# A change to a kernel

A Trainium2 kernel in raw Bass. Each change is traced through the code before it is run; then its result is given, and at the end why.

## The inputs

The reference program's inputs, by name, type and shape:

~~~text
x: float32 [8, 512, 512]
ctx_512: float32 [8, 64, 128]
L0_xattn_Wq: float32 [512, 512]
L0_xattn_Wkv_expand: float32 [1024, 128]
L0_xattn_Wout: float32 [512, 512]
L0_ffn_router_w: float32 [8, 512]
L0_ffn_wg: float32 [8, 512, 256]
L0_ffn_wu: float32 [8, 512, 256]
L0_ffn_wd: float32 [8, 256, 512]
L0_ffn_sg_w: float32 [512, 256]
L0_ffn_sg_b: float32 [256]
L0_ffn_su_w: float32 [512, 256]
L0_ffn_su_b: float32 [256]
L0_ffn_sd_w: float32 [256, 512]
L0_ffn_sd_b: float32 [512]
~~~

## The kernel

This version passes the check below. Parts that the changes do not touch are left out, as marked.

~~~python
import concourse.bass as bass
from concourse import mybir
from contextlib import ExitStack
F32 = mybir.dt.float32
F16 = mybir.dt.float16
I32 = mybir.dt.int32
U32 = mybir.dt.uint32
ALU = mybir.AluOpType
ACT = mybir.ActivationFunctionType
AX = mybir.AxisListType
P = 128
B, S, H = 8, 512, 512
NH, HD = 16, 32
SK, L = 64, 128
E, I = 8, 256
C = H // P
CI = I // P
PAIRS = NH // 2
HPC = P // HD
TPB = S // P
T = B * S // P
TOKENS = T * P
SLOTS = 2 * T + E - 1
VW = HD + 1
ROW = H + E
Y_RING = 4
ADD_BEHIND = 6
# ... lines 28 to 30 left out
ENTRIES = T + SLOTS
# ... lines 32 to 53 left out
VALUE_PAIRS = ((0, 6, 0), (3, 0, 2), (1, 2, 4), (2, 2, 6))
# ... lines 55 to 57 left out
def xattn_moe(nc, x, ctxT, wqT, wkT, wvT, woT, routerT, experts, shared, sh_b, sd_b, out):
    xn_dram = nc.dram_tensor("normed_tokens", [TOKENS, ROW], F32, kind="Internal").ap()
# ... lines 60 to 62 left out
    with stack:
        def sb(name, shape, dt=F32):
            return stack.enter_context(nc.sbuf_tensor(name, shape, dt))
        def sem(name):
            return stack.enter_context(nc.semaphore(name))
# ... lines 68 to 90 left out
        ident = sb("ident", [P, P])
# ... lines 92 to 109 left out
        x_in = sb("x_in", [P, 4, ROW])
        xn1 = sb("xn1", [P, H])
        xn1T = sb("xn1T", [P, 2, C, P], F16)
        qT = sb("qT", [P, 2, C, P], F16)
        probs = sb("probs", [P, NH, SK])
        probsT = sb("probsT", [P, 2, PAIRS, P], F16)
        attn = sb("attn", [P, NH, HD])
        attnT = sb("attnT", [P, 2, C, P], F16)
        xy = sb("xy", [P, 2, H])
        x1, base = xy[:, 0, :], xy[:, 1, :]
        xn2 = sb("xn2", [P, 2, ROW])
        xn2T = sb("xn2T", [P, 2, C, P], F16)
        silu_g = sb("silu_g", [P, I])
# ... lines 123 to 132 stand in the diff
        recip = sb("recip", [P, NH])
        head_max = sb("head_max", [P, NH])
        sums_out = hidT[:, 2:4, :, :, :].rearrange("p n v c q -> p (n v c q)")
# ... lines 136 to 143 left out
        xn2_flat = xn2[:, :, :].rearrange("p a h -> p (a h)")
        tri = xn1[:, 0:P]
        ones_pp = xn1[:, P:2 * P]
        iota_s = xn1[:, 2 * P:2 * P + SLOTS]
        iota_p16 = xn1[:, 3 * P:4 * P].bitcast(F16)[:, 0:P]
        iota_s16 = xn1[:, 3 * P:4 * P].bitcast(F16)[:, P:P + SLOTS]
# ... lines 150 to 158 left out
        SE = SLOTS * E
# ... lines 160 to 164 left out
        at_tabs = [tabs[:, n * SLOTS:(n + 1) * SLOTS] for n in range(4)]
        gate_scale_at, up_scale_at = at_tabs[0:2]
        gather_at, add_at = [a.bitcast(U32) for a in at_tabs[2:4]]
        expert_of = sb("expert_of", [1, SLOTS], I32)
        adds_before = sb("adds_before", [1, SLOTS - 1], I32)
        adds_before_f = sb("adds_before_f", [1, 2, SLOTS - 1])
        probsT_flat = probsT[:, :, :, :].rearrange("p v r q -> p (v r q)")
# ... lines 172 to 179 stand in the diff
        y_w_terms = sb("y_w_terms", [P, E])
        psum = stack.enter_context(nc.psum_tensor("psum", [P, 8, 512], F32))
        def bank(n, k=1):
            return psum[:, n:n + k, :].rearrange("p n w -> p (n w)")
        def flat(t4):
            return t4.rearrange("p c q -> p (c q)")
        waits_met = sem("waits_met")
        ctx_in, wq_in, wo_in, wsh_in, bias_in = [sem(n) for n in ("ctx_in", "wq_in", "wo_in", "wsh_in", "bias_in")]
        const_made, const_ready, kv_zeroed = sem("const_made"), sem("const_ready"), sem("kv_zeroed")
        mags_ready, mags_turned, diag_ready, mags_spread, maxima_read, scale_chain, scales_ready = [sem(n) for n in (
            "mags_ready", "mags_turned", "diag_ready", "mags_spread", "maxima_read", "scale_chain", "scales_ready")]
        wq_hi, wq_split, wo_split, wsh_split = [sem(n) for n in ("wq_hi", "wq_split", "wo_split", "wsh_split")]
        k_mm, k_hi, k_split, v_mm, v_hi, v_split, k_bd_ready, v_bd_ready = [sem(n) for n in (
            "k_mm", "k_hi", "k_split", "v_mm", "v_hi", "v_split", "k_bd_ready", "v_bd_ready")]
        expert_in, e_mags, e_mags_stored, e_mags_back, e_chain, e_scales_ready, piece_hi, piece_split = [
            sem(n) for n in ("expert_in", "e_mags", "e_mags_stored", "e_mags_back", "e_chain", "e_scales_ready",
                             "piece_hi", "piece_split")]
        xa_loaded = [sem(f"xa_loaded{i}") for i in range(2)]
        xr_loaded = [sem(f"xr_loaded{i}") for i in range(2)]
        ln_chain = [sem("ln1_chain"), sem("ln2_chain")]
        ln_var = [sem("ln1_var"), sem("ln2_var")]
        ln_eps = [sem("ln1_eps"), sem("ln2_eps")]
        ln_pow = [sem("ln1_pow"), sem("ln2_pow")]
        ln_rstd = [sem("ln1_rstd"), sem("ln2_rstd")]
        xn1_ready, xn1T_mm, xn1T_hi, xn1T_ready, q_mm, qT_hi, qT_ready = [sem(n) for n in (
            "xn1_ready", "xn1T_mm", "xn1T_hi", "xn1T_ready", "q_mm", "qT_hi", "qT_ready")]
        scores_mm, max_ready, shifted, probs_ready = [sem(n) for n in ("scores_mm", "max_ready", "shifted", "probs_ready")]
        probsT_mm, probsT_hi, probsT_ready, av_mm, recip_ready, attn_ready = [sem(n) for n in (
            "probsT_mm", "probsT_hi", "probsT_ready", "av_mm", "recip_ready", "attn_ready")]
        attnT_mm, attnT_hi, attnT_ready, proj_mm, x1_ready, x1b_ready = [sem(n) for n in (
            "attnT_mm", "attnT_hi", "attnT_ready", "proj_mm", "x1_ready", "x1b_ready")]
        xn2_ready, xn2_hi, xn2_parts, xn2_turned, xT_stored, router_mm, logits_ready, logits_stored, base_stored = [
            sem(n) for n in ("xn2_ready", "xn2_hi", "xn2_parts", "xn2_turned", "xT_stored", "router_mm",
                             "logits_ready", "logits_stored", "base_stored")]
        xn2_stored = [sem(f"xn2_stored{i}") for i in range(2)]
        terms_ready = sem("terms_ready")
        sums_ready, wq_scale_ready = sem("sums_ready"), sem("wq_scale_ready")
        route_const, route_chain, both_ready, rank_mm = [sem(n) for n in (
            "route_const", "route_chain", "both_ready", "rank_mm")]
        hot_ready, hot_used = sem("hot_ready"), sem("hot_used")
        gather_ready, add_ready, experts_ready, tables_ready = [sem(n) for n in (
            "gather_ready", "add_ready", "experts_ready", "tables_ready")]
        adds_ready, add_turn = sem("adds_ready"), sem("add_turn")
        y_added = [sem(f"y_added{i}") for i in range(2)]
        gathered = [sem(f"gathered{i}") for i in range(4)]
# ... lines 225 to 234 stand in the diff
            "down_mm", "y_w_made", "y_w_ready", "y_ready")]
        def live(tile):
            return not isinstance(tile, int) or 0 <= tile < T
        def wait(eng, semaphore, value):
            if not isinstance(value, int) or value > 0:
                eng.wait_ge(semaphore, value)
        def plain(eng):
            eng.sem_inc(waits_met, 1)
        def over_tiles(eng, step, entry):
            for b in range(3):
                for j in range(TPB):
                    step(b, j)
            with eng.Fori(3, B) as b:
                for j in range(TPB):
                    step(b, j)
            for tile in range(T, T + LAG):
                step(tile // TPB, tile % TPB)
                if tile > T:
                    entry(2 * (tile - T) - 2)
            for n in range(2 * LAG - 3, ENTRIES + 3):
                entry(n)
        def entry_amid(tile, entry):
            if isinstance(tile, int) and tile > T + 1:
                entry(2 * (tile - T) - 3)
        def elive(n):
# ... lines 260 to 265 stand in the diff
            return None if isinstance(e, int) and not 0 <= e < E else e
        def pieces_at(b, j):
            e = found(b - 3 if j == 0 else b - 2)
            return (None, ()) if e is None or j == 1 else (e, ((4, 5), None, (0, 1), (2, 3))[j])
        def raw_piece(e, k):
            return exp_raw[:, bass.ds(e * WE + k * PIECE, PIECE)]
        def split_piece(e, v, k):
            return w_exp[:, bass.ds(e, 1), v, k * PIECE:(k + 1) * PIECE].rearrange("p o w -> p (o w)")
# ... lines 274 to 287 left out
        def _(sp):
            def load_x(tile, j):
                wait(sp, xn1_ready, tile - 1)
                sp.dma_start(x_in[:, j % 2, 0:H], x[bass.ds(tile * P, P), :]).then_inc(xa_loaded[j % 2], 16)
            def load_again(tile, j):
                wait(sp, x1_ready, tile - 1)
                sp.dma_start(x_in[:, 2 + j % 2, 0:H], x[bass.ds(tile * P, P), :]).then_inc(xr_loaded[j % 2], 16)
# ... lines 295 to 308 left out
            def step(b, j):
                tile = TPB * b + j
                t3, t5, t6 = tile - 3, tile - 5, tile - 6
# ... lines 312 to 319 left out
                if live(t6):
                    sp.wait_ge(xn2_turned, 16 * (t6 + 1))
                    sp.dma_start(xT_dram[bass.ds(t6 * P, P), :], xn2T[:, :, :, :].rearrange("p v c q -> p (v c q)")
                                 ).then_inc(xT_stored, 16)
                if live(t5):
                    sp.wait_ge(x1b_ready, t5 + 1)
                    sp.dma_start(out[bass.ds(t5 * P, P), :], base).then_inc(base_stored, 16)
# ... lines 327 to 333 left out
                if j >= 2 and e is not None:
                    load_expert(e, j - 2)
                if j == 0 and found(b - 1) is not None:
                    load_expert(b - 1, 2)
                if j == 3 and found(b - 1) is not None:
                    to_dram(b - 1)
# ... lines 340 to 353 stand in the diff
                    sp.wait_ge(logits_ready, t6 + 1)
                    sp.dma_start(xn_dram[bass.ds(t6 * P, P), H:ROW],
                                 logits[:, bass.ds(t6, 1), :].rearrange("p o e -> p (o e)")).then_inc(logits_stored, 16)
            def load_shared(n):
                if n >= 4:
                    sp.wait_ge(up_mm, n - 3)
# ... lines 360 to 362 left out
                sp.dma_start(xgT[n % 4].rearrange("p v c q -> p (v c q)"), xT_dram[n * P:(n + 1) * P, :]
# ... lines 364 to 366 left out
                    sp.wait_ge(y_stored[n % Y_RING], 16 * (n // Y_RING))
                sp.wait_ge(base_stored, 16 * (n + 1))
                sp.dma_start(y[:, n % Y_RING, :], out[n * P:(n + 1) * P, :]).then_inc(base_back[n % Y_RING], 16)
# ... lines 370 to 376 stand in the diff
                    load_base(n - 1)
                if n + 3 < T:
# ... lines 379 to 391 left out
            for b in range(3):
                for j in range(TPB):
                    step(b, j)
            with sp.Fori(3, B - 1) as b:
                for j in range(TPB):
                    step(b, j)
            for j in range(TPB):
                step(B - 1, j)
            for tile in range(T, T + LAG):
                step(tile // TPB, tile % TPB)
# ... lines 402 to 405 left out
                if tile > T + 2:
                    entry(2 * (tile - T) - 4)
# ... lines 408 to 429 stand in the diff
            pool.memset(too_late[:, :], 0.0).then_inc(const_made, 1)
            pool.memset(minus_half[:, :], -0.5).then_inc(const_made, 1)
            pool.wait_ge(const_made, 3)
            pool.affine_select(out=ident[:, :], in_=ident[:, :], compare_op=ALU.not_equal, fill=1.0, base=0,
                               pattern=[[-1, P]], channel_multiplier=1).then_inc(const_ready, 1)
            pool.wait_ge(const_ready, 1)
            pool.tensor_copy(ident16[:, :], ident[:, :]).then_inc(const_ready, 1)
# ... lines 437 to 445 left out
            def inv_std(which, tile):
                pool.wait_ge(ln_var[which], tile + 1)
                wait(pool, (xn1_ready, xn2_ready)[which], tile)
# ... lines 449 to 458 left out
            def low_piece(e, k):
                pool.wait_ge(piece_hi, 2 * (e * PIECES + k + 1))
                plain(pool)
                pool.tensor_tensor(split_piece(e, 1, k), piece[:, :], split_piece(e, 0, k),
                                   ALU.subtract).then_inc(piece_split, 1)
            def low_weights(dst, scaled, start, size, done):
                pool.tensor_tensor(dst[:, 1, start:start + size], scaled[:, start:start + size],
                                   dst[:, 0, start:start + size], ALU.subtract).then_inc(done, 1)
# ... lines 467 to 481 left out
            def batch_keys(b):
                for h in range(HPC):
                    rows = slice(HD * h, HD * h + HD)
                    plain(pool)
                    pool.tensor_copy(k_bd[rows, :, :, h, :], k_all[rows, :, :, bass.ds(b * SK, SK)]).then_inc(k_bd_ready, 1)
# ... lines 487 to 495 left out
            def step(b, j):
                tile = TPB * b + j
                t2, t3, t4, t5, t6 = [tile - n for n in range(2, 7)]
# ... lines 499 to 509 left out
                if live(t5):
                    pool.wait_ge(xn2_hi, t5 + 1)
# ... lines 512 to 514 left out
                    pool.tensor_tensor(xn2p[:, 1, :], xn2[:, (j + 1) % 2, 0:H], xn2p[:, 0, :],
                                       ALU.subtract).then_inc(xn2_parts, 1)
                if pieces:
                    low_piece(e, pieces[0])
                if j == 1 and live(t2 + 1):
# ... lines 520 to 523 left out
                    if live(t5):
                        pool.wait_ge(xn2_parts, t5 + 1)
# ... lines 526 to 540 left out
            for b in range(3):
                for j in range(TPB):
                    step(b, j)
            with pool.Fori(3, B) as b:
                for j in range(TPB):
                    step(b, j)
            for tile in range(T, T + LAG):
                step(tile // TPB, tile % TPB)
# ... lines 549 to 554 stand in the diff
            pool.affine_select(out=tri, in_=tri, compare_op=ALU.is_ge, fill=0.0, base=-1,
                               pattern=[[1, P]], channel_multiplier=-1).then_inc(route_const, 1)
            def iota(dst, pattern, base_value, per_partition):
# ... lines 558 to 562 left out
            iota(iota_s, [[1, SLOTS]], 0, 0)
            iota(iota_s16, [[1, SLOTS]], 0, 0)
            iota(iota_e, [[1, E]], 0, 0)
            iota(token_no.rearrange("p (h t) -> p h t", h=2), [[0, 2], [P, T // 2]], 1, 1)
            iota(adds_before_f[:, 0, :], [[16, (SLOTS - 1) // 2], [0, 2]], 0, 0)
            for k in range(PIECES):
                low_piece(E - 1, k)
            pool.wait_ge(gather_ready, 1)
            for i in range(2):
                pool.wait_ge(xn2_stored[i], 16 * T // 2)
# ... lines 573 to 578 stand in the diff
            def add(t):
                pool.wait_ge(y_ready, T + t + 1)
                wait(pool, y_added[t % 2], 16 * (t // 2))
# ... lines 582 to 584 left out
                pool.indirect_dma_start(out, bass.IndirectOffsetOnAxis(add_at[:, t:t + 1], 0),
                                        y[:, t % Y_RING, :], None, bounds_check=TOKENS - 1, oob_is_err=False,
                                        compute_op=ALU.add).then_inc(y_added[t % 2], 16)
            for t in range(SLOTS + ADD_BEHIND):
                if t < SLOTS:
                    gather(t)
                if t == ADD_BEHIND:
# ... lines 592 to 594 left out
                if t >= ADD_BEHIND:
                    add(t - ADD_BEHIND)
            for i in range(2):
                pool.wait_ge(y_added[i], 16 * ((SLOTS + 1 - i) // 2))
        @block.scalar
        def _(act):
            def copy(dst, src, scale, done):
                act.activation(dst, src, ACT.Copy, scale=scale).then_inc(done, 1)
# ... lines 603 to 651 left out
            def high_piece(e, k):
                which = 0 if k < GU // PIECE else 1
                esc_now = esc[:, bass.ds(e, 1), which]
                act.wait_ge(e_scales_ready, e + 1)
# ... lines 656 to 658 left out
                copy(piece[:, :], raw_piece(e, k), esc_now, piece_hi)
            def step(b, j):
                tile = TPB * b + j
                t1, t2, t3, t4, t5, t6 = [tile - n for n in range(1, 7)]
                e, pieces = pieces_at(b, j)
                if live(t2):
                    act.wait_ge(q_mm, t2 + 1)
                    copy(flat(qT[:, 0, :, :]), bank(5), Q_DOWN, qT_hi)
                if isinstance(t2, int) and t2 in (1, 2):
                    high_values(t2 + 1)
                if live(t4):
                    act.wait_ge(attnT_mm, t4 + 1)
                    copy(flat(attnT[:, 0, :, :]), bank(4), 1.0, attnT_hi)
                if live(t3):
                    for n in range(2):
                        act.wait_ge(probsT_mm, 2 * t3 + n + 1)
                        copy(probsT_flat[:, 4 * P * n:4 * P * n + 4 * P], bank(n), P_UP, probsT_hi)
                if live(t1) and not (isinstance(t1, int) and t1 == 0):
# ... lines 677 to 688 stand in the diff
                if live(tile):
                    act.wait_ge(ln_rstd[0], tile + 1)
                    act.activation(xn1[:, :], x_in[:, j % 2, 0:H], ACT.Identity, bias=rstd[:, 0, 2:3],
                                   scale=rstd[:, 0, 1:2]).then_inc(xn1_ready, 1)
                if isinstance(tile, int):
                    more_weights(tile)
                if live(t6):
                    act.wait_ge(router_mm, t6 + 1)
                    wait(act, logits_ready, t6 - 1)
                    copy(logit_terms[:, j % 2, :], psum[:, 6, 0:2 * E], sc[:, S_R:S_R + 1], terms_ready)
# ... lines 699 to 702 left out
                if measured is not None and j == 1:
                    expert_sums(measured, 0)
                    expert_sums(measured, 1)
                if live(t2):
                    act.wait_ge(shifted, t2 + 1)
                    act.activation(probs[:, :, :], probs[:, :, :], ACT.Exp, scale=sc[:, S_EXP:S_EXP + 1]).then_inc(probs_ready, 1)
# ... lines 709 to 713 left out
                if measured is not None and j == 2:
# ... lines 715 to 720 left out
            def hot_tokens(quad):
                act.wait_ge(hot_at_ready, quad + 1)
                for i in range(4):
                    tok = 4 * quad + i
                    copy(hot_hi[quad % 2][:, :, i, :], hot_hi[quad % 2][:, :, i, :], token_no[:, tok:tok + 1], hot_hi_ready)
# ... lines 726 to 743 stand in the diff
                        act.wait_ge(gate_mm, m + 1)
                        for o in range(CI):
                            ins = act.activation(silu_g[:, o * P:(o + 1) * P], psum[:, GATE_BANK[m % 2], o * P:(o + 1) * P],
                                                 ACT.Silu, bias=sh_bias[:, o:o + 1], scale=sc[:, S_GU:S_GU + 1])
                        ins.then_inc(silu_ready, 1)
                        act.wait_ge(hid_ready, m + 1)
                        wait(act, down_mm, m - 3)
                        copy(flat(hidT[:, m % 4, 0, :, :]), hid[:, :], sc[:, S_HID:S_HID + 1], hidT_hi)
                        if HOT_AT <= n < HOT_AT + QUADS:
                            hot_tokens(n - HOT_AT)
                        if ROUTE_AT <= n < ROUTE_AT + PIECES:
                            high_piece(E - 1, n - ROUTE_AT)
# ... lines 756 to 763 stand in the diff
        def _(dve):
            links = [0]
            def link(ins):
# ... lines 767 to 771 left out
            def largest(group):
# ... lines 773 to 775 left out
                link(dve.tensor_reduce(mag_max[0:n, group - 1:group], psum[0:n, MAG_BANK[group - 1], 0:P], AX.X, ALU.max))
                dve.tensor_scalar(mag_diag[0:n, group - 1, 0:n], ident[0:n, 0:n], mag_max[0:n, group - 1:group], None,
# ... lines 778 to 792 left out
            def low(dst, src, scale, high, done):
                dve.scalar_tensor_tensor(dst, src, scale, high, ALU.mult, ALU.subtract).then_inc(done, 1)
# ... lines 795 to 867 left out
            def expert_scales(e, n):
# ... lines 869 to 890 left out
                if n == 6:
                    dve.tensor_scalar(esc[:, bass.ds(e, 1), :].rearrange("p o n -> p (o n)"), i2, W_UP, None, ALU.mult
                                      ).then_inc(e_scales_ready, 1)
            def step(b, j):
# ... lines 895 to 899 left out
                if live(tile):
                    dve.wait_ge(xa_loaded[j % 2], 16 * (TPB // 2 * b + j // 2 + 1))
# ... lines 902 to 909 left out
                if live(t4):
                    dve.wait_ge(attnT_hi, t4 + 1)
                    dve.tensor_tensor(flat(attnT[:, 1, :, :]), bank(4), flat(attnT[:, 0, :, :]),
                                      ALU.subtract).then_inc(attnT_ready, 1)
# ... lines 914 to 934 left out
                if live(t2):
                    dve.wait_ge(max_ready, t2 + 1)
                    dve.tensor_tensor(probs[:, :, :], scores, head_max[:, :, None].to_broadcast([P, NH, SK]),
                                      ALU.subtract).then_inc(shifted, 1)
# ... lines 939 to 945 left out
                if live(t4):
                    dve.wait_ge(proj_mm, t4 + 1)
                    dve.wait_ge(xr_loaded[j % 2], 16 * (TPB // 2 * b + j // 2 - 1))
                    wait(dve, x1b_ready, t4)
                    wait(dve, xn2_ready, t4)
# ... lines 951 to 1077 left out
            def route_scale(n):
                if n == 0:
                    for i in range(2):
                        dve.wait_ge(xn2_stored[i], 16 * T // 2)
# ... lines 1082 to 1085 left out
            def route_turns():
# ... lines 1087 to 1090 left out
                dve.tensor_copy(adds_before[:, :], adds_before_f[:, 1, :]).then_inc(adds_ready, 1)
# ... lines 1092 to 1115 left out
                    route_scale(1)
                if n == HOT_AT + QUADS + 5:
                    route_turns()
# ... lines 1119 to 1136 stand in the diff
                    dve.wait_ge(gathered[tm % 4], 16 * (tm // 4 + 1))
                    wait(dve, y_w_ready, tm)
                    dve.scalar_tensor_tensor(y_w_terms[:, :], x_in[:, tm % 4, H:ROW], 1.0, y_scale_at[:, tm, :],
                                             ALU.mult, ALU.mult).then_inc(y_w_made, 1)
                    dve.wait_ge(y_w_made, tm + 1)
                    dve.wait_ge(y_ready, m - 3)
                    dve.tensor_reduce(y_w[:, tm % 4, :], y_w_terms[:, :], AX.X, ALU.add).then_inc(y_w_ready, 1)
                if elive(m):
                    dve.wait_ge(silu_ready, m + 1)
                    dve.wait_ge(up_mm, m + 1)
                    if tm is None:
                        wait(dve, hidT_ready, m)
                        up = psum[:, UP_BANK[m % 2], 0:I]
                        for o in range(CI):
                            here = slice(o * P, (o + 1) * P)
                            ins = dve.scalar_tensor_tensor(hid[:, here], up[:, here], sh_bias[:, CI + o:CI + o + 1],
                                                           silu_g[:, here], ALU.add, ALU.mult)
                        ins.then_inc(hid_ready, 1)
                        route(n)
# ... lines 1156 to 1165 stand in the diff
                    k, tk = kd, ranked(kd)
                    dve.wait_ge(down_mm, k + 1)
                    if tk is None:
                        dve.wait_ge(base_back[k % Y_RING], 16 * (k // Y_RING + 1))
                        dve.scalar_tensor_tensor(y[:, k % Y_RING, :], bank(DOWN_BANK[k % 2]), col(sc, S_BASE),
                                                 y[:, k % Y_RING, :], ALU.mult, ALU.add).then_inc(y_ready, 1)
                    else:
                        if tk < Y_RING:
                            dve.wait_ge(y_stored[k % Y_RING], 16 * (k // Y_RING))
                        else:
                            dve.wait_ge(y_added[tk % 2], 16 * (tk // 2 - 1))
                        dve.tensor_scalar(y[:, k % Y_RING, :], bank(DOWN_BANK[k % 2]), y_w[:, tk % 4, :], None, ALU.mult
# ... lines 1178 to 1181 left out
        def _(pe):
            def transposes(dst, src, n, done):
                for c in range(n):
                    last = pe.transpose(dst[:, c * P:(c + 1) * P], src[:, c * P:(c + 1) * P], ident[:, :])
                last.then_inc(done, 1)
            PASSES = ((0, 0), (0, 1), (1, 0))
            def product(dst, lhsT, rhs, n, done=None):
                for c in range(n):
                    for a, z in PASSES:
                        last = pe.matmul(dst, lhsT(a, c), rhs(z, c), start=(c == 0 and a == z == 0),
                                         stop=(c == n - 1 and a == 1))
                if done is not None:
                    last.then_inc(done, 1)
            def chunks(t4):
                return lambda v, c: t4[:, v, c, :]
            def columns(w, width, first=0):
                return lambda v, c: w[:, v, first + c * width:first + (c + 1) * width]
            def turn_magnitudes(group):
# ... lines 1200 to 1204 left out
                pe.transpose(psum[0:z - a, MAG_BANK[group - 1], 0:P], mags[:, a:z], ident[:, :]).then_inc(mags_turned, 1)
# ... lines 1206 to 1211 left out
            def values(n):
                for i in range(2):
                    last = pe.matmul(bank(value_banks(n)[i]), ctx_sb[:, 2 * VALUE_PAIRS[n][0] + i, :, :].rearrange(
                        "p d k -> p (d k)"), wv_sb, start=True, stop=True)
                last.then_inc(v_mm, 1)
            def first_products():
                pe.wait_ge(ctx_in, 4 * 16)
                for c in range(C):
# ... lines 1220 to 1222 left out
                    last = pe.matmul(psum[:, c, :].rearrange("p (b k) -> p b k", b=B), wk_sb[:, c * P:(c + 1) * P],
                                     ctx_sb[:, :, 0, :], start=True, stop=True)
                last.then_inc(k_mm, 1)
# ... lines 1226 to 1235 left out
            def turned(dst, xT, weights, n, done):
                for o in range(n):
                    for c in range(C):
                        for a, z in PASSES:
                            last = pe.matmul(dst[:, o * P:(o + 1) * P], weights(a, c, o), xT[:, z, c, :],
                                             start=(c == 0 and a == z == 0), stop=(c == C - 1 and a == 1))
                last.then_inc(done, 1)
            def step(b, j):
                tile = TPB * b + j
                t1, t2, t3, t4, t5, t6 = [tile - n for n in range(1, 7)]
# ... lines 1246 to 1280 left out
                if live(t2):
# ... lines 1282 to 1287 left out
                    for c in range(C):
                        dst = psum[:, 2 + c // 2, (c % 2) * 2 * P:(c % 2) * 2 * P + 2 * P]
                        for a, z in PASSES:
                            last = pe.matmul(dst, qT[:, a, c, :], k_bd[:, z, c, :, :].rearrange("p h k -> p (h k)"),
                                             start=(a == z == 0 and (j != 2 or c % 2 == 0)), stop=(a == 1 and j != 2))
                        if j == 2 and c % 2 == 1:
                            last = pe.matmul(bank(2 + c // 2).rearrange("p (h k) -> p h k", k=SK), ident16[:, :],
                                             too_late[:, None, :].to_broadcast([P, 2 * HPC, SK]), start=False, stop=True)
                    last.then_inc(scores_mm, 1)
                if isinstance(b, int) and (b, j) == (1, 1):
                    turn_magnitudes(3)
                if live(t6):
# ... lines 1300 to 1304 left out
                    for c in range(C):
                        for a in ((0, 1), (1, 0))[c == C - 1]:
                            if a == 0:
                                last = pe.matmul(psum[:, 6, 0:2 * E].rearrange("p (v e) -> p v e", v=2), xn2T[:, 0, c, :],
                                                 both_parts[:, c, :, :], start=(c == 0), stop=(c == C - 1))
                            else:
                                last = pe.matmul(psum[:, 6, 0:E], xn2T[:, 1, c, :], w_r[:, 0, c * E:(c + 1) * E],
                                                 start=False, stop=False)
                    last.then_inc(router_mm, 1)
# ... lines 1314 to 1320 left out
                if live(t3):
# ... lines 1322 to 1324 left out
                    for r in range(PAIRS):
                        dst = psum[:, r // 4, (r % 4) * 2 * VW:(r % 4 + 1) * 2 * VW]
                        for a, z in PASSES:
                            last = pe.matmul(dst, probsT[:, a, r, :], v_bd[:, z, r, :, :].rearrange("p h w -> p (h w)"),
                                             start=(a == z == 0), stop=(a == 1))
                    last.then_inc(av_mm, 1)
# ... lines 1331 to 1333 left out
            def rank():
# ... lines 1335 to 1338 left out
                pe.matmul(psum[:, RANK_BANK, TE:2 * TE], ones_pp, both, start=True, stop=True).then_inc(rank_mm, 1)
            def hot(quad):
# ... lines 1341 to 1343 left out
                for k in range(2):
                    for i in range(4):
                        last = pe.matmul(psum[:, HOT_BANK, half * SLOTS:(half + 1) * SLOTS], hot_lo[:, n, k, i, :],
                                         hot_hi[n][:, k, i, :], start=(quad % (QUADS // 2) == k == i == 0),
                                         stop=(quad % (QUADS // 2) == QUADS // 2 - 1 and (k, i) == (1, 3)))
                last.then_inc(hot_used, 1)
# ... lines 1350 to 1352 left out
            def expert_part(e, v, first, size):
                return w_exp[:, bass.ds(e, 1), v, first:first + size].rearrange("p o w -> p (o w)")
            def entry(n):
                m, k = n - 1, n - 2
                t, tm, tk = ranked(n), ranked(m), ranked(k)
                if n == ROUTE_AT + 4:
                    rank()
# ... lines 1360 to 1368 stand in the diff
                        if m == 0:
                            pe.wait_ge(wsh_split, 7)
                            pe.wait_ge(shifted, T)
                        pe.wait_ge(shared_in[m % 4], 16 * (m // 4 + 1))
                        turned(bank(GATE_BANK[m % 2]), xgT[m % 4],
                               lambda v, c, o: w_sh[:, v, c * 2 * I + o * P:c * 2 * I + (o + 1) * P], CI, gate_mm)
# ... lines 1375 to 1397 stand in the diff
                    if tk is None:
# ... lines 1399 to 1405 stand in the diff
                        pe.wait_ge(experts_ready, 1)
                        pe.wait_ge(piece_split, E * PIECES)
# ... lines 1408 to 1441 left out
~~~

## The check

Each version is built for the chip and then run in the instruction-level simulator with its race detector on. The run must end, and the outputs must be finite and agree with the reference within bounds. A version can fail by a data race, a semaphore race, a deadlock, NaN or inf, wrong values, a read of memory that it has not written, or a refusal by the build. The simulator fills memory that was never written with NaN and refuses most reads of bytes that still belong to an earlier tile.

## Change 1, to the kernel above

~~~diff
--- before.py
+++ after.py
@@ -123,10 +123,10 @@
         hid = sb("hid", [P, I])
         hidT = sb("hidT", [P, 4, 2, CI, P], F16)
         xn2p = sb("xn2p", [P, 2, H], F16)
-        hid_parts = xn2p[:, :, :].rearrange("p r (v i) -> p r v i", v=2)
         tabs = sb("tabs", [P, 4 * SLOTS])
         piece = sb("piece", [P, PIECE])
         mag_rows = sb("mag_rows", [P, P * 3])
+        ident_h = mag_rows[:, :].bitcast(F16)[:, 0:P]
         stats = sb("stats", [P, 2, 6])
         moments = sb("moments", [P, 2, 2])
         rstd = sb("rstd", [P, 2, 3])
@@ -172,8 +172,7 @@
         xgT = [a.rearrange("p (v c q) -> p v c q", v=2, c=C) for a in (
             xn1T[:, :, :, :].rearrange("p v c q -> p (v c q)"), qT[:, :, :, :].rearrange("p v c q -> p (v c q)"),
             probsT_flat[:, 0:8 * P], probsT_flat[:, 8 * P:16 * P])]
-        GATE_BANK, UP_BANK, DOWN_BANK, XG_BANK, RANK_BANK, HOT_BANK, LAST_BANK = (5, 7), (2, 3), (0, 1), (4, 6), 4, 6, 4
-        GU_BANK, HT_BANK = GATE_BANK, UP_BANK
+        GATE_BANK, UP_BANK, DOWN_BANK, XG_BANK, RANK_BANK, HOT_BANK = (5, 7), (2, 3), (0, 1), (4, 6), 4, 6
         y = w_q[:, :, :].rearrange("p v w -> p (v w)").bitcast(F32).rearrange("p (r w) -> p r w", r=Y_RING)
         attn_flat = attn[:, :, :].rearrange("p h d -> p (h d)")
         y_w = sb("y_w", [P, 4, 1])
@@ -225,10 +224,10 @@
         shared_in = [sem(f"shared_in{i}") for i in range(4)]
         base_back = [sem(f"base_back{i}") for i in range(Y_RING)]
         y_stored = [sem(f"y_stored{i}") for i in range(Y_RING)]
-        xg_mm, xgT_hi, xgT_ready, gate_mm, up_mm, silu_ready, hid_ready, hidT_hi, hidT_ready = [
-            sem(n) for n in ("xg_mm", "xgT_hi", "xgT_ready", "gate_mm", "up_mm", "silu_ready", "hid_ready", "hidT_hi", "hidT_ready")]
-        last_mm, last_hi, last_ready = sem("last_mm"), sem("last_hi"), sem("last_ready")
-        parts_hi, parts_ready, hid_turned = sem("parts_hi"), sem("parts_ready"), [sem(f"hid_turned{i}") for i in range(4)]
+        ident_h_made = sem("ident_h_made")
+        xg_mm, xgT_ready, gate_mm, up_mm, silu_ready, hid_ready, hidT_hi, hidT_ready = [
+            sem(n) for n in ("xg_mm", "xgT_ready", "gate_mm", "up_mm", "silu_ready", "hid_ready", "hidT_hi", "hidT_ready")]
+        x_turned = [sem(f"x_turned{i}") for i in range(4)]
         wo_scaled, wsh_scaled = sem("wo_scaled"), sem("wsh_scaled")
         hot_at_ready, hot_hi_ready = sem("hot_at_ready"), sem("hot_hi_ready")
         down_mm, y_w_made, y_w_ready, y_ready = [sem(n) for n in (
@@ -260,6 +259,10 @@
             return 0 <= n < ENTRIES
         def down_at(n):
             return n - 3 if elive(n - 3) else None
+        def gathered_parts(t, v):
+            return x_in[:, t % 4, 0:H].bitcast(F16)[:, v * H:(v + 1) * H]
+        def xg_turned(t):
+            return bank(XG_BANK[t % 2]).bitcast(F16)[:, 0:H]
         def ranked(n):
             return n - T if T <= n < ENTRIES else None
         def found(e):
@@ -340,14 +343,12 @@
                 if isinstance(tile, int) and tile == T + 1:
                     load_shared(1)
                 if live(t5):
-                    sp.wait_ge(xn2_ready, t5 + 1)
-                    sp.dma_start(xn_dram[bass.ds(t5 * P, P), 0:H], xn2[:, (j + 1) % 2, 0:H]
-                                 ).then_inc(xn2_stored[(j + 1) % 2], 16)
-                if live(t5):
                     sp.wait_ge(xn2_parts, t5 + 1)
                     wait(sp, router_mm, t5)
                     wait(sp, xT_stored, 16 * t5)
                     plain(sp)
+                    sp.dma_start(xn_dram[bass.ds(t5 * P, P), 0:H], xn2p[:, :, :].rearrange("p v h -> p (v h)").bitcast(F32)
+                                 ).then_inc(xn2_stored[(j + 1) % 2], 16)
                     sp.dma_start_transpose(xn2T[:, :, :, :].rearrange("p v c q -> p (v c) q"),
                                            xn2p[:, :, :].rearrange("p v h -> p (v h)")).then_inc(xn2_turned, 16)
                 if live(t6):
@@ -370,7 +371,13 @@
             def store_shared(n):
                 sp.wait_ge(y_ready, n + 1)
                 sp.dma_start(out[n * P:(n + 1) * P, :], y[:, n % Y_RING, :]).then_inc(y_stored[n % Y_RING], 16)
+            def turn_x(t):
+                sp.wait_ge(gathered[t % 4], 16 * (t // 4 + 1))
+                sp.wait_ge(up_mm, T + t - 3)
+                sp.dma_start_transpose(xgT[t % 4][:, 0, :, :], gathered_parts(t, 0)).then_inc(x_turned[t % 4], 16)
             def entry(n):
+                if n >= T - 1:
+                    turn_x(n - T + 1)
                 if 0 <= n - 4 < T:
                     store_shared(n - 4)
                 if 0 <= n - 1 < T:
@@ -408,22 +415,17 @@
                     entry(2 * (tile - T) - 3)
             for n in range(2 * LAG - 4, T + 4):
                 entry(n)
-            sp.wait_ge(adds_ready, 1)
-            def turn_hid(t):
-                sp.wait_ge(parts_ready, t + 1)
-                wait(sp, down_mm, T + t - 3)
-                sp.dma_start_transpose(hidT[:, t % 4, :, :, :].rearrange("p v c q -> p (v c) q"),
-                                       hid_parts[:, t % 2, :, :].rearrange("p v i -> p (v i)")
-                                       ).then_inc(hid_turned[t % 4], 16)
             def pass_turn(t):
+                if t == 3:
+                    sp.wait_ge(adds_ready, 1)
                 before_t = sp.value_load(adds_before[0:1, t - 1:t], min_val=16, max_val=16 * SLOTS)
                 sp.wait_ge(y_added[(t - 1) % 2], before_t)
                 sp.sem_inc(add_turn, 1)
-            for t in range(SLOTS + 1):
-                if t < SLOTS - 1:
-                    turn_hid(t)
-                if t >= 4:
-                    pass_turn(t - 1)
+            for t in range(5, SLOTS + ADD_BEHIND):
+                if t - ADD_BEHIND >= 3:
+                    pass_turn(t - ADD_BEHIND)
+                if t < SLOTS:
+                    turn_x(t)
         @block.gpsimd
         def _(pool):
             pool.memset(ident[:, :], 0.0).then_inc(const_made, 1)
@@ -549,6 +551,8 @@
             pool.wait_ge(av_mm, T)
             pool.wait_ge(xn1T_mm, T)
             pool.wait_ge(x1_ready, T)
+            pool.wait_ge(e_scales_ready, E)
+            pool.tensor_copy(ident_h, ident[:, :]).then_inc(ident_h_made, 1)
             pool.memset(tri, 1.0).then_inc(route_const, 1)
             pool.memset(ones_pp, 1.0).then_inc(route_const, 1)
             pool.wait_ge(route_const, 1)
@@ -573,6 +577,9 @@
             pool.wait_ge(logits_stored, 16 * T)
             def gather(t):
                 wait(pool, y_w_ready, t - 3)
+                wait(pool, xg_mm, t - 3)
+                if t >= 4:
+                    pool.wait_ge(x_turned[t % 4], 16 * (t // 4))
                 pool.indirect_dma_start(x_in[:, t % 4, :], None, xn_dram,
                                         bass.IndirectOffsetOnAxis(gather_at[:, t:t + 1], 0)
                                         ).then_inc(gathered[t % 4], 16)
@@ -677,12 +684,13 @@
                     turn_first(t1)
                 if live(t5):
                     act.wait_ge(ln_rstd[1], t5 + 1)
-                    wait(act, xn2_stored[(j + 1) % 2], 16 * (TPB // 2 * b + (j - 5) // 2))
+                    wait(act, xn2_parts, t5 - 1)
                     act.activation(xn2[:, (j + 1) % 2, 0:H], x1, ACT.Identity, bias=rstd[:, 1, 2:3],
                                    scale=rstd[:, 1, 1:2]).then_inc(xn2_ready, 1)
                 if live(t5):
                     act.wait_ge(xn2_ready, t5 + 1)
                     wait(act, xn2_turned, 16 * t5)
+                    wait(act, xn2_stored[j % 2], 16 * (TPB // 2 * b + j // 2 - 2))
                     copy(xn2p[:, 0, :], xn2[:, (j + 1) % 2, 0:H], 1.0, xn2_hi)
                 if isinstance(t2, int) and t2 == 0:
                     high_values(1)
@@ -726,18 +734,13 @@
             def entry(n):
                 m, k = n - 1, n - 2
                 t, tm, tk = ranked(n), ranked(m), ranked(k)
-                if tk == SLOTS - 1:
-                    act.wait_ge(last_mm, 1)
-                    act.wait_ge(down_mm, T + tk - 3)
-                    copy(flat(hidT[:, tk % 4, 0, :, :]), bank(LAST_BANK)[:, 0:I], 1.0, last_hi)
-                elif tk is not None:
+                if tk is not None:
                     act.wait_ge(hid_ready, k + 1)
-                    if tk >= 2:
-                        act.wait_ge(hid_turned[(tk - 2) % 4], 16 * ((tk - 2) // 4 + 1))
-                    copy(hid_parts[:, tk % 2, 0, :], hid[:, :], 1.0, parts_hi)
+                    act.wait_ge(down_mm, k - 3)
+                    copy(flat(hidT[:, k % 4, 0, :, :]), hid[:, :], 1.0, hidT_hi)
                 if t is not None:
                     act.wait_ge(xg_mm, t + 1)
-                    copy(flat(xgT[n % 4][:, 0, :, :]), bank(XG_BANK[t % 2]), 1.0, xgT_hi)
+                    copy(flat(xgT[n % 4][:, 1, :, :]), xg_turned(t), 1.0, xgT_ready)
                 if elive(m):
                     wait(act, hid_ready, m)
                     if tm is None:
@@ -756,8 +759,8 @@
                     else:
                         if tm == 0:
                             act.wait_ge(tables_ready, 1)
-                        act.wait_ge(up_mm, m + 1)
-                        act.activation(silu_g[:, :], psum[:, GU_BANK[m % 2], 0:I], ACT.Silu, scale=gate_scale_at[:, tm:tm + 1]
+                        act.wait_ge(gate_mm, m + 1)
+                        act.activation(silu_g[:, :], psum[:, GATE_BANK[m % 2], 0:I], ACT.Silu, scale=gate_scale_at[:, tm:tm + 1]
                                        ).then_inc(silu_ready, 1)
             over_tiles(act, step, entry)
         @block.vector
@@ -1119,18 +1122,10 @@
             def entry(n):
                 m, k = n - 1, n - 2
                 t, tm, tk = ranked(n), ranked(m), ranked(k)
-                if tk == SLOTS - 1:
-                    dve.wait_ge(last_hi, 1)
-                    dve.tensor_tensor(flat(hidT[:, tk % 4, 1, :, :]), bank(LAST_BANK)[:, 0:I], flat(hidT[:, tk % 4, 0, :, :]),
-                                      ALU.subtract).then_inc(last_ready, 1)
-                elif tk is not None:
-                    dve.wait_ge(parts_hi, tk + 1)
-                    dve.tensor_tensor(hid_parts[:, tk % 2, 1, :], hid[:, :], hid_parts[:, tk % 2, 0, :], ALU.subtract
-                                      ).then_inc(parts_ready, 1)
-                if t is not None:
-                    dve.wait_ge(xgT_hi, t + 1)
-                    dve.tensor_tensor(flat(xgT[n % 4][:, 1, :, :]), bank(XG_BANK[t % 2]), flat(xgT[n % 4][:, 0, :, :]),
-                                      ALU.subtract).then_inc(xgT_ready, 1)
+                if tk is not None:
+                    dve.wait_ge(hidT_hi, k + 1)
+                    dve.tensor_tensor(flat(hidT[:, k % 4, 1, :, :]), hid[:, :], flat(hidT[:, k % 4, 0, :, :]), ALU.subtract
+                                      ).then_inc(hidT_ready, 1)
                 if tm is not None:
                     if tm == 0:
                         dve.wait_ge(tables_ready, 1)
@@ -1156,10 +1151,8 @@
                         dve.wait_ge(hidT_hi, m + 1)
                         low(flat(hidT[:, m % 4, 1, :, :]), hid[:, :], col(sc, S_HID), flat(hidT[:, m % 4, 0, :, :]), hidT_ready)
                     else:
-                        if tm == 0:
-                            dve.wait_ge(hidT_ready, m)
-                        wait(dve, parts_ready, tm)
-                        dve.scalar_tensor_tensor(hid[:, :], psum[:, GU_BANK[m % 2], I:2 * I], up_scale_at[:, tm:tm + 1],
+                        dve.wait_ge(hidT_ready, m)
+                        dve.scalar_tensor_tensor(hid[:, :], psum[:, UP_BANK[m % 2], 0:I], up_scale_at[:, tm:tm + 1],
                                                  silu_g[:, :], ALU.mult, ALU.mult).then_inc(hid_ready, 1)
                 kd = down_at(n)
                 if kd is not None:
@@ -1360,9 +1353,14 @@
                 if HOT_AT + 2 <= n < HOT_AT + 2 + QUADS:
                     hot(n - HOT_AT - 2)
                 if t is not None:
+                    if t == 0:
+                        pe.wait_ge(ident_h_made, 1)
                     pe.wait_ge(gathered[t % 4], 16 * (t // 4 + 1))
                     wait(pe, xgT_ready, t - 1)
-                    transposes(bank(XG_BANK[t % 2]), x_in[:, t % 4, :], C, xg_mm)
+                    for c in range(C):
+                        last = pe.transpose(xg_turned(t)[:, c * P:(c + 1) * P], gathered_parts(t, 1)[:, c * P:(c + 1) * P],
+                                            ident_h)
+                    last.then_inc(xg_mm, 1)
                 if elive(m):
                     wait(pe, hid_ready, m - 1)
                     if tm is None:
@@ -1375,23 +1373,17 @@
                         turned(bank(UP_BANK[m % 2]), xgT[m % 4],
                                lambda v, c, o: w_sh[:, v, c * 2 * I + I + o * P:c * 2 * I + I + (o + 1) * P], CI, up_mm)
                     else:
+                        pe.wait_ge(x_turned[tm % 4], 16 * (tm // 4 + 1))
                         pe.wait_ge(xgT_ready, tm + 1)
                         e = expert_now[tm % 4]
-                        product(bank(GU_BANK[m % 2]), chunks(xgT[m % 4]),
-                                lambda v, c: expert_part(e, v, c * 2 * I, 2 * I), C, up_mm)
-                if n == ENTRIES + 1:
-                    pe.wait_ge(hid_ready, ENTRIES)
-                    pe.wait_ge(xgT_ready, SLOTS)
-                    transposes(bank(LAST_BANK), hid, CI, last_mm)
+                        turned(bank(GATE_BANK[m % 2]), xgT[m % 4],
+                               lambda v, c, o: expert_part(e, v, c * 2 * I + o * P, P), CI, gate_mm)
+                        turned(bank(UP_BANK[m % 2]), xgT[m % 4],
+                               lambda v, c, o: expert_part(e, v, c * 2 * I + I + o * P, P), CI, up_mm)
                 k = down_at(n)
                 if k is not None:
                     tk = ranked(k)
-                    if tk == SLOTS - 1:
-                        pe.wait_ge(last_ready, 1)
-                    elif tk is None:
-                        pe.wait_ge(hidT_ready, k + 1)
-                    else:
-                        pe.wait_ge(hid_turned[tk % 4], 16 * (tk // 4 + 1))
+                    pe.wait_ge(hidT_ready, k + 1)
                     wait(pe, y_ready, k - 1)
                     if k < 2:
                         pe.wait_ge(attn_ready, T)
@@ -1399,7 +1391,7 @@
                         product(bank(DOWN_BANK[k % 2]), chunks(hidT[:, k % 4]), columns(w_sh, H, GU), CI, down_mm)
                     else:
                         e = expert_now[tk % 4]
-                        product(bank(DOWN_BANK[k % 2]), chunks(hidT[:, tk % 4]),
+                        product(bank(DOWN_BANK[k % 2]), chunks(hidT[:, k % 4]),
                                 lambda v, c: expert_part(e, v, GU + c * H, H), CI, down_mm)
                 if t is not None:
                     if t == 0:
~~~

### Trace

1. Hunks in order.
 - `hid_parts` goes; `ident_h` becomes an F16 view of `mag_rows`.
 - `GU_BANK`, `HT_BANK` and `LAST_BANK` go; experts use `GATE_BANK` (5,7) and `UP_BANK` (2,3).
 - Semaphores: `ident_h_made` and `x_turned[4]` are new; `xgT_hi`, `last_*`, `parts_*` and `hid_turned` go.
 - Helpers `gathered_parts` and `xg_turned` are new.
 - sp: `xn_dram` columns 0:H take the hi/lo halves of `xn2p`; `turn_x` is new; `turn_hid` goes; the `pass_turn` loop is recut.
 - pool: makes `ident_h`; `gather` gets two waits.
 - act: waits change on `xn2` and `xn2p`; it writes `hidT` hi and `xgT` low.
 - dve: writes `hidT` low and `hid`.
 - pe: F16 transposes of the low half; `turned` for gate and up; `hidT_ready` for all k.

2. Constants: T = 8·512/128 = 32, SLOTS = 64+8−1 = 71, ENTRIES = 103, C = 4, CI = 2. T%4 = 0, so `xgT[n % 4]` and `xgT[t % 4]` agree, as do `hidT` slots k%4 and tk%4.

3. `xn2` rewrite. Its old guard was the store; now it is `wait(act, xn2_parts, t5 - 1)`. Slot t5%2 last held tile t5−2, whose readers are act's own hi copy and pool's subtract. A count of t5−1 covers tiles 0..t5−2. Pool waits `xn2_hi`, so act's read precedes too. `route_scale` waits for `xn2_stored`, and each store waits for `xn2_parts`, so a later reuse of `xn2` remains ordered.

4. `xn2p` rewrite. It now has two DMA readers: the transpose, covered by `xn2_turned` at 16·t5, and the new store. Does `xn2_stored[j % 2]` at 16·(2b + j//2 − 2) cover tile t5−1? Tile 0 at b=1, j=1: value 0, skipped. Tile 1 at j=2: index 0, value 16, and tile 0's store incremented index (1+1)%2 = 0. Tile 2 at j=3: index 1, 16·(2+1−2) = 16, tile 1's only store. Tile 31 at b=9, j=0: index 0, 16·16 = 256, the full even count for tile 30. The formula holds. Pool's write of half 1 follows `xn2_hi`.

5. Bits through `xn_dram`: 1024 F16 seen as 512 F32 fill 0:H exactly. Logits still fill H:ROW. Finite F16 pairs cannot form an F32 NaN, since the upper half would need F16 exponent 31. Pool still waits for 16·16 on each `xn2_stored` and for `logits_stored`.

6. `gather(t)` overwrites slot t%4 of `x_in`. Readers of t−4: dve's `y_w_terms` (`y_w_ready` ≥ t−3), PE's low transpose (`xg_mm` ≥ t−3), sp's DMA (`x_turned[t % 4]` ≥ 16·(t//4)). At t=4: 1, 1 and 16 on index 0; at t=70: 67, 67 and 272 on index 2, where tiles 2,6,..,66 are 17. All three are covered. These same waits show that all waiters on `gathered[t%4]` have passed before its next increment.

7. `turn_x(t)` writes `xgT[t%4]` half 0. Old readers are the products of entry T+t−4; `up_mm` ≥ T+t−3 says they finished, and gate precedes up on PE. Act's half 1 is written after `xg_mm`, issued by PE after those same products. The Trainium skill (TensorE) says matmuls complete in program order, so that also covers half 1. PE then waits for `x_turned` and `xgT_ready`. The next `turn_x` on that index waits for an `up_mm` which follows PE's wait, so no ambiguous count appears.

8. DMA transpose legality: 2-byte data, 128 partitions, SBUF destination, on SP. Slot stride is 520·4 = 2080 B = 65·32, so slots keep 32-byte alignment relative to the base. The Trainium skill (DMA) warns about two transpose streams in flight at once; all printed transposing DMAs are on SP.

9. Low half: `pe.transpose` with F16 input, F16 identity, F16 output in bank 4 or 6. The Trainium skill (PSUM) has transposes writing the input dtype, at unit step with even runs, each element in place. 512 F16 = 1024 B fit in a bank. Act may read F16 there. `xgT_ready` ≥ t−1 frees the bank of t−2.

10. `ident_h` over `mag_rows`: who could still use those bytes? `pool.wait_ge(e_scales_ready, E)` stands before the copy; that increment is the last link of dve's `expert_scales(7)`. The lines using `mag_rows` are left out, but their measurement chain ends there. PE waits for `ident_h_made`. Could the new pool wait hang? It follows all pool steps and `x1_ready` T; act's `high_piece(E-1)` already needs `e_scales_ready` = 8. Whether dve needs route constants before expert 7's scales lies in left-out lines.

11. Layout change of the expert path. `product` gave [token, 2I]; `turned` gives [i within chunk, o·128 + token]. Do the scales still apply? `gate_scale_at[:, tm:tm+1]` is one expert value per slot, already applied across all token partitions, so broadcasting down partitions serves equally. Weight columns c·2I + o·P and c·2I + I + o·P match the shared form. `hid` is thus already transposed and copies flat into `hidT[:, k%4, v]`; down multiplies with `hidT` chunk c and rows c·H. Consistent.

12. Expert reuse. Gate/up banks of m−2: `hid_ready` ≥ m−1 covers both act's and dve's reads. `hid`: dve waits `hidT_ready` ≥ m, made by its own earlier subtract in the same entry (tk = tm−1); for tm=0, 32 shared increments. That subtract waits for `hidT_hi`, so act's read is done. `hidT` slot: `down_mm` ≥ k−3. `silu_g`: act waits `hid_ready` ≥ m. PE's down waits `hidT_ready` k+1, made at dve entry n−1. No cycle there; the last trip k=102 is at n=105 = ENTRIES+2, within the loop.

13. sp queue: `turn_x(0)` at n=31 precedes `store_shared(27)` and `load_base(30)`. Do gather 0's routing inputs need them? Dve's `route` calls end at n=32, whose kd = 29 needs `load_base(29)`, issued at n=30. Base 30 is first wanted at n=33. `turn_x(4)` at n=35 needs `up_mm` 33: PE entry 33, whose down k=30 comes after it. `store_shared(31)` follows and dve first waits for it at k=35.

14. Tail: t=5..76. t=9 gives `pass_turn(3)`, t=76 gives `pass_turn(70)`, as before. `pass_turn(p)` waits on adds ≤ p−1. `add(p−1)` needs `y_ready` T+p, made around entry T+p+2, whose m is slot p+1; turns to p+5 are already issued. Pool's `gather(p+6)` precedes `add(p)` and needs x_turned of p+2, also issued. `turn_x(p+6)` needs `up_mm` T+p+3, reached with y_added no later than add(p−5). No loop closes. The `adds_ready` wait precedes the first `value_load`.

15. Riskiest are `ident_h` in `mag_rows`, closed by `e_scales_ready` ≥ E, and the `xn2p` store, closed by `xn2_stored[j % 2]`. Dynamic expert weights move to the stationary operand; the Trainium skill does not say whether a register offset there is limited. No printed line fails, so a pass is forecast, the residue being hidden routing order or a builder refusal.

Verdict before the run: it passes the check (chance of passing: 77 in 100).

### Result

The version passed the check.

## Why change 1 passed

A near version deadlocked:

~~~text
DeadlockException: Deadlock detected!
simulate(): machine quiescent with 6 timeline(s) still parked — deadlock:
  Core 0: ACT waits for PE, PE waits for SP, SP waits for DVE, DVE waits for ACT.
  The program has branches, so an instruction said to be still to come may never run.
  Core 0: ACT is stuck at I-4687 (Activation, kernel.py:761): gate_mm (Sem220) is 32 and must be >= 33. PE I-11942 (Matmult, kernel.py:1231) would add 1, but comes 40 instructions after I-11822, where PE is stuck; 70 more instructions would add to it.
[cut]
~~~

From that version to this one:

~~~diff
--- before.py
+++ after.py
@@ -372,5 +372,11 @@
                 sp.wait_ge(y_ready, n + 1)
                 sp.dma_start(out[n * P:(n + 1) * P, :], y[:, n % Y_RING, :]).then_inc(y_stored[n % Y_RING], 16)
+            def turn_x(t):
+                sp.wait_ge(gathered[t % 4], 16 * (t // 4 + 1))
+                sp.wait_ge(up_mm, T + t - 3)
+                sp.dma_start_transpose(xgT[t % 4][:, 0, :, :], gathered_parts(t, 0)).then_inc(x_turned[t % 4], 16)
             def entry(n):
+                if n >= T - 1:
+                    turn_x(n - T + 1)
                 if 0 <= n - 4 < T:
                     store_shared(n - 4)
@@ -410,8 +416,4 @@
             for n in range(2 * LAG - 4, T + 4):
                 entry(n)
-            def turn_x(t):
-                sp.wait_ge(gathered[t % 4], 16 * (t // 4 + 1))
-                sp.wait_ge(up_mm, T + t - 3)
-                sp.dma_start_transpose(xgT[t % 4][:, 0, :, :], gathered_parts(t, 0)).then_inc(x_turned[t % 4], 16)
             def pass_turn(t):
                 if t == 3:
@@ -420,5 +422,5 @@
                 sp.wait_ge(y_added[(t - 1) % 2], before_t)
                 sp.sem_inc(add_turn, 1)
-            for t in range(SLOTS + ADD_BEHIND):
+            for t in range(5, SLOTS + ADD_BEHIND):
                 if t - ADD_BEHIND >= 3:
                     pass_turn(t - ADD_BEHIND)
~~~

The riskiest place is the order of SP's queue where shared entries give way to expert slots. `store_shared(n - 4)` waits for `y_ready`. `store_shared(30)`, in `entry(34)`, needs `y_ready` 31. DVE makes that at `kd` = 30 in its entry 33, after `dve.wait_ge(silu_ready, m + 1)` with m = 32. ACT's silu for m = 32 needs `gate_mm` 33, and PE issues those products only after `pe.wait_ge(x_turned[tm % 4], ...)` for slot 0.

The near version called `turn_x` only from `for t in range(SLOTS + ADD_BEHIND)`, after `entry(35)`. SP therefore parked, likely at `store_shared(30)`, before it had issued `turn_x(0)`. The message names this ring, ACT, PE, SP, DVE, with `gate_mm` at 32 and 33 wanted; the exact SP line is cut off.

Here `if n >= T - 1:` and `turn_x(n - T + 1)` put turns 0 to 4 in entries 31 to 35, each ahead of that entry's store. Turn 0 precedes `store_shared(30)` and turn 1 precedes `store_shared(31)`. `range(5, ...)` continues without repeating one. The rule comes from the code: SP must issue a turn before any wait that depends on its result.

The trace in hindsight. The forecast was right. Step 13 decided it, but only in part: it asked who wants the stores and bases that follow the turns. It did not follow `store_shared(30)` back through `y_ready` 31 and silu 33 to `x_turned[0]`, and step 15 ranked `ident_h` and `xn2p` as the risks instead. Step 10 rested on left-out `mag_rows` lines, step 11 on left-out table contents, and step 14 partly on the left-out waits in `add`. The pass settles, for the simulator, the doubts about hidden routing order and a builder refusal, the dynamic stationary weights included. The chip was not run.

To carry over. When a change gives an engine's queue a new job in a pipeline handover, follow every wait queued ahead of the job's first issue back to its producers, and check that none of them needs the job's own result.
